# A change to a kernel

A Trainium2 kernel in raw Bass. Each change is traced through the code before it is run; then its result is given, and at the end why.

## The kernel

This version passes the check below.

~~~python
from contextlib import ExitStack
import numpy as np
import concourse.bass as bass
from concourse import mybir
F32 = mybir.dt.float32
F32R = mybir.dt.float32r
I32 = mybir.dt.int32
ACT = mybir.ActivationFunctionType
ALU = mybir.AluOpType
P = 128
D = 128
TABLES = 26
VECS = TABLES + 1
LOOKUPS = 8
LOOK_ROWS = 1000
LOOK_K = 125
LOOK_CH = LOOK_ROWS // LOOK_K
UNIT_CH = LOOK_CH // 2
LOAD_K = LOOK_K // 16 * 16
RAWS = 4
SLOTS = 4
GATHERS = TABLES - LOOKUPS
ROWS = 1 + GATHERS
ROW = 28
HALF = ROW // 2
FOLD = HALF - 1
QUAD = 32
PAIRS = VECS * (VECS - 1) // 2
CHUNKS = 3
CHUNK = PAIRS // CHUNKS
GROUP = 4
GROUPS = -(-ROWS // GROUP)
DVE_GROUPS = (2,)
ACT_GROUPS = (0, 1, 3, 4)
PARTS = LOOKUPS // 2
GRAM_PARTS = tuple(QUAD * n // PARTS for n in range(PARTS + 1))
H1, H2 = 512, 256
def pair_rows(fields):
    vector = [0] + [1 + f for f in fields]
    rows = []
    for i in range(FOLD):
        for p in range(VECS):
            a, b = (p, i + HALF) if p < i + HALF else (i, p - FOLD)
            a, b = sorted((vector[a], vector[b]))
            rows.append(a * VECS - a * (a + 1) // 2 + b - a - 1)
    return np.array(rows)
def build(nc, dense, ids, look_ids, tables, look_tables, w1_dense, w1_pairs, b1, w2, b2, w3,
          fold_mask, identity, row_numbers, out):
    batch = dense.shape[0]
    tiles = batch // P
    pairs = tiles // 2
    assert tiles % 2 == 0 and pairs >= 3 and len(tables) == GATHERS and GROUPS == 5
    PAIR = 2 * P
    with ExitStack() as ctx:
        def sb(name, shape, dt=F32):
            return ctx.enter_context(nc.sbuf_tensor(name, shape, dt))
        def psum(name, shape):
            return ctx.enter_context(nc.psum_tensor(name, shape, F32))
        def sem(name):
            return ctx.enter_context(nc.semaphore(name))
        ids_sb = [sb(f"ids{j}", [P, GATHERS], I32) for j in range(2)]
        vecs = [sb(f"vecs{j}", [P, ROWS, D]) for j in range(2)]
        vecs_T = [sb(f"vecs_T{j}", [D, P, ROW]) for j in range(2)]
        raw = [sb(f"raw{k}", [P, LOOK_CH * D]) for k in range(RAWS)]
        look_hi = sb("look_hi", [LOOK_K, LOOKUPS, LOOK_CH, D], F32R)
        look_lo = sb("look_lo", [LOOK_K, LOOKUPS, LOOK_CH, D], F32R)
        assert LOOKUPS % 2 == 0 and LOOKUPS % SLOTS == 0
        STEP_IDS = LOOKUPS // 2
        step_ids = [sb(f"step_ids{a}", [P, STEP_IDS, PAIR], I32) for a in range(2)]
        onehot = sb("onehot", [LOOK_K, SLOTS, UNIT_CH, PAIR], F32R)
        looked = sb("looked", [D, LOOKUPS, PAIR])
        row_no = sb("row_no", [P, LOOK_CH])
        gram_rows = sb("gram_rows", [P, 2, FOLD, QUAD])
        pair_rows_sb = sb("pair_rows_sb", [P, PAIRS])
        block_ip = pair_rows_sb[:, :].rearrange("p (i m) -> p i m", i=FOLD)
        dense_T = sb("dense_T", [D, PAIR])
        pairs_T = sb("pairs_T", [P, CHUNKS, PAIR])
        h1_T = sb("h1_T", [P, H1 // P, PAIR])
        h2_T = raw[0][:, 0:H2 // P * PAIR].rearrange("p (c b) -> p c b", c=H2 // P)
        y_row = raw[1][0:1, 0:PAIR]
        w1_sb = sb("w1_sb", [P, 1 + CHUNKS, H1])
        w2_sb = sb("w2_sb", [P, H1 // P, H2])
        b2_sb = sb("b2_sb", [P, H2 // P])
        w3_sb = sb("w3_sb", [P, H2 // P])
        ident = sb("ident", [P, P])
        mask = sb("mask", [P, FOLD, FOLD], I32)
        vec_dve = psum("vec_dve", [P, GROUP, P])
        vec_act = [psum(f"vec_act{j}", [P, GROUP, P]) for j in range(2)]
        gram = psum("gram", [P, QUAD, QUAD])
        small = psum("small", [P, 512])
        hid1 = psum("hid1", [P, 2, PAIR])
        look_bank = psum("look_ps", [D, 512])
        look_ps = [look_bank[:, 0:PAIR], vec_dve[:, :, :].rearrange("p v b -> p (v b)")[:, 0:PAIR]]
        pairs_ps = small[:, 0:CHUNKS * P].rearrange("p (c b) -> p c b", c=CHUNKS)
        hid2 = small[:, :].rearrange("p (c b) -> p c b", c=H2 // P)
        y_ps = small[0:1, 0:PAIR]
        hid1_bank = hid1[:, :, :].rearrange("p o b -> p (o b)")
        pairs_end = [bank[:, 0:CHUNKS * P].rearrange("p (c b) -> p c b", c=CHUNKS) for bank in (look_bank, hid1_bank)]
        gram_banks = gram[:, :, :].rearrange("p g n -> p (g n)")
        vec_banks = [bank[:, :, :].rearrange("p v b -> p (v b)") for bank in (*vec_act, vec_dve)]
        hid1_end = [look_bank[:, 0:PAIR], gram_banks[:, 0:PAIR], gram_banks[:, 512:512 + PAIR], vec_banks[0][:, 0:PAIR]]
        hid2_end = [small[:, 0:PAIR], vec_banks[1][:, 0:PAIR]]
        y_end = vec_banks[2][0:1, 0:PAIR]
        def raw_table(f):
            return raw[f % RAWS][0:LOOK_K, :].rearrange("p (c d) -> p c d", c=LOOK_CH)
        w1_dense_raw = raw[0][:, 0:2 * H1].rearrange("p (c n) -> p c n", c=2)
        ids_in = [sem(f"ids_in{j}") for j in range(2)]
        dense_in = [sem(f"dense_in{j}") for j in range(2)]
        gathered = [sem(f"gathered{j}") for j in range(2)]
        gathered_end = [sem(f"gathered_end{q}") for q in range(GROUPS)]
        step_ids_in = [sem(f"step_ids_in{a}") for a in range(2)]
        table_in = [sem(f"table_in{n}") for n in range(LOOKUPS)]
        table_high, table_split = sem("table_high"), sem("table_split")
        w1_dense_in = sem("w1_dense_in")
        onehot_made, onehot_used, looked_up, merged = sem("onehot_made"), sem("onehot_used"), sem("looked_up"), sem("merged")
        gather_begun, fold_begun = sem("gather_begun"), sem("fold_begun")
        half_gram = sem("half_gram")
        ident_in, weights_in, mask_in, row_no_in = sem("ident_in"), sem("weights_in"), sem("mask_in"), sem("row_no_in")
        dve_set, w1d_summed = sem("dve_set"), sem("w1d_summed")
        turned_dve, turned_act = sem("turned_dve"), sem("turned_act")
        copied_dve, copied_act = sem("copied_dve"), sem("copied_act")
        dense_copied = sem("dense_copied")
        gram_ready, gram_turned = sem("gram_ready"), sem("gram_turned")
        half_turned, half_copied, folded = sem("half_turned"), sem("half_copied"), sem("folded")
        pairs_ready, pairs_copied = sem("pairs_ready"), sem("pairs_copied")
        h1_ready, h1_copied = sem("h1_ready"), sem("h1_copied")
        h2_ready, h2_copied = sem("h2_ready"), sem("h2_copied")
        y_ready, y_copied, y_out = sem("y_ready"), sem("y_copied"), sem("y_out")
        def at(n):
            return bass.ds(n * P, P)
        def positive(n):
            return not isinstance(n, int) or n > 0
        FIRST_TURN = 4
        def units(a):
            return [(i, (a * LOOKUPS + i) // 2, (a * LOOKUPS + i) % 2) for i in range(LOOKUPS)]
        with nc.Block() as block:
            @block.sync
            def _(sp):
                def load_ids(t, j, n):
                    if positive(n):
                        sp.wait_ge(gathered[j], 16 * GATHERS * n)
                    sp.dma_start(ids_sb[j][:, :], ids[at(t), :]).then_inc(ids_in[j], 16)
                def load_dense(t, j):
                    if positive(t - 1):
                        sp.wait_ge(turned_act, len(ACT_GROUPS) * (t - 1))
                    sp.dma_start(vecs[j][:, 0, :], dense[at(t), :]).then_inc(dense_in[j], 16)
                def load_step(s, a, pair):
                    if positive(s - 1):
                        sp.wait_ge(onehot_made, LOOKUPS * (s - 1))
                    first = a * LOOKUPS // 2
                    src = look_ids[first:first + STEP_IDS, bass.ds(pair * PAIR, PAIR)]
                    sp.dma_start(step_ids[a][:, :, :],
                                 src.unsqueeze(0).broadcast_to([P, STEP_IDS, PAIR])).then_inc(step_ids_in[a], 16)
                def load_table(f):
                    if f >= RAWS:
                        sp.wait_ge(table_split, f - RAWS + 1)
                    src = look_tables[f].rearrange("(p c) d -> p c d", c=LOOK_CH)
                    for rows in (slice(0, LOAD_K), slice(LOAD_K, LOOK_K)):
                        sp.dma_start(raw_table(f)[rows], src[rows]).then_inc(table_in[f], 16)
                def load_weight(dst, src):
                    sp.dma_start(dst, src).then_inc(weights_in, 16)
                load_ids(0, 0, 0)
                sp.dma_start(row_no[:, :], row_numbers).then_inc(row_no_in, 16)
                load_step(0, 0, 0)
                load_table(0)
                load_ids(1, 1, 0)
                sp.dma_start(ident[:, :], identity).then_inc(ident_in, 16)
                load_table(1)
                load_dense(0, 0)
                load_table(2)
                load_step(1, 1, 0)
                load_dense(1, 1)
                load_table(3)
                sp.dma_start(mask[:, :, :].rearrange("p i q -> p (i q)"), fold_mask).then_inc(mask_in, 16)
                load_weight(b2_sb[:, :], b2)
                load_weight(w3_sb[:, :], w3)
                for f in range(4, LOOKUPS):
                    load_table(f)
                load_step(2, 0, 1)
                load_ids(2, 0, 1)
                load_weight(w1_sb[0:CHUNK, 1:3, :], w1_pairs[0:2 * CHUNK, :].rearrange("(c k) n -> k c n", k=CHUNK))
                load_weight(w1_sb[0:CHUNK, 3, :], w1_pairs[2 * CHUNK:3 * CHUNK, :])
                load_weight(w1_sb[CHUNK:CHUNK + 1, 3, :], b1)
                load_step(3, 1, 1)
                load_dense(2, 0)
                load_ids(3, 1, 1)
                load_weight(w2_sb[:, :, :], w2.rearrange("(c k) n -> k c n", k=P))
                sp.wait_ge(table_split, RAWS + 1)
                sp.dma_start(w1_dense_raw, w1_dense.rearrange("(c k) n -> k c n", k=D)).then_inc(w1_dense_in, 16)
                load_dense(3, 1)
                with sp.Fori(2, pairs) as r:
                    load_step(2 * r, 0, r)
                    load_ids(2 * r, 0, r)
                    load_step(2 * r + 1, 1, r)
                    load_dense(2 * r, 0)
                    load_ids(2 * r + 1, 1, r)
                    load_dense(2 * r + 1, 1)
                sp.wait_ge(y_out, 16 * (pairs + 1))
            @block.gpsimd
            def _(pool):
                def gather(t, j, n, by_group=False):
                    if positive(t - 1):
                        pool.wait_ge(turned_act, len(ACT_GROUPS) * (t - 1))
                    pool.wait_ge(ids_in[j], 16 * n)
                    pool.sem_inc(gather_begun, 1)
                    for k in range(GATHERS):
                        if k == GATHERS // 2 and positive(t - 1):
                            pool.wait_ge(half_gram, t - 1)
                            pool.sem_inc(gather_begun, 1)
                        nc.gpsimd.indirect_dma_start(
                            out=vecs[j][:, 1 + k, :], out_offset=None, in_=tables[k],
                            in_offset=bass.IndirectOffsetOnAxis(ap=ids_sb[j][:, k:k + 1], axis=0),
                        ).then_inc(gathered_end[(1 + k) // GROUP] if by_group else gathered[j], 16)
                gather(0, 0, 1)
                gather(1, 1, 1)
                with pool.Fori(1, pairs - 1) as r:
                    gather(2 * r, 0, r + 1)
                    gather(2 * r + 1, 1, r + 1)
                gather(tiles - 2, 0, pairs)
                gather(tiles - 1, 1, pairs, by_group=True)
            @block.tensor
            def _(pe):
                def turn_group(t, j, q, looked_before):
                    if q in DVE_GROUPS:
                        n = len(DVE_GROUPS) * t + DVE_GROUPS.index(q)
                        bank, ready, copied, free = vec_dve, turned_dve, copied_dve, n
                        pe.wait_ge(looked_up, looked_before)
                    else:
                        k = ACT_GROUPS.index(q)
                        n = len(ACT_GROUPS) * t + k
                        bank, ready, copied, free = vec_act[k % 2], turned_act, copied_act, n - 1
                    if positive(free):
                        pe.wait_ge(copied, free)
                    for v in range(q * GROUP, min(ROWS, (q + 1) * GROUP)):
                        last = nc.tensor.transpose(bank[:, v - q * GROUP, :], vecs[j][:, v, :], ident[:, :])
                    last.then_inc(ready, 1)
                def look_up(s, a, pair, i, turned=0):
                    _, f, half = units(a)[i]
                    bank = look_ps[f % 2]
                    if isinstance(pair, int) and pair == 0 and half == 0:
                        pe.wait_ge(table_split, f + 1)
                    pe.wait_ge(onehot_made, LOOKUPS * s + i + 1)
                    if half == 0 and positive(LOOKUPS * pair + f - 1):
                        pe.wait_ge(looked_up, LOOKUPS * pair + f - 1)
                    if half == 0 and f % 2 == 1 and positive(turned):
                        pe.wait_ge(copied_dve, len(DVE_GROUPS) * turned)
                    for c in range(UNIT_CH):
                        ch = half * UNIT_CH + c
                        nc.tensor.matmul(bank, look_hi[:, f, ch, :], onehot[:, i % SLOTS, c, :],
                                         start=ch == 0, stop=False)
                        last = nc.tensor.matmul(bank, look_lo[:, f, ch, :], onehot[:, i % SLOTS, c, :],
                                                start=False, stop=ch == LOOK_CH - 1)
                    last.then_inc(onehot_used, 1)
                def pairs_out(t, bank=pairs_ps):
                    pe.wait_ge(folded, t + 1)
                    if positive(t):
                        pe.wait_ge(pairs_copied, t)
                    for c in range(CHUNKS):
                        last = nc.tensor.transpose(
                            bank[0:CHUNK, c, :],
                            pair_rows_sb[:, c * CHUNK:(c + 1) * CHUNK], ident[:, :])
                    last.then_inc(pairs_ready, 1)
                def layer1_operands(o):
                    cols = slice(o * P, (o + 1) * P)
                    operands = [(w1_sb[:, 0, cols], dense_T[:, :])]
                    for c in range(CHUNKS):
                        k = CHUNK + (c == CHUNKS - 1)
                        operands.append((w1_sb[0:k, 1 + c, cols], pairs_T[0:k, c, :]))
                    return operands
                def layer2_operand(o, c):
                    return w2_sb[:, c, o * P:(o + 1) * P], h1_T[:, c, :]
                def layer1(m, half):
                    if half == 0:
                        pe.wait_ge(pairs_copied, 2 * m + 2)
                        pe.wait_ge(dense_copied, 2 * m + 2)
                    if half == 1:
                        pe.wait_ge(h1_copied, 2 * m + 1)
                    for o in range(2):
                        for c, operand in enumerate(layer1_operands(2 * half + o)):
                            last = nc.tensor.matmul(hid1[:, o, :], *operand, start=c == 0, stop=c == CHUNKS)
                    last.then_inc(h1_ready, 1)
                def layer2_begin(m, t):
                    pe.wait_ge(h1_copied, 2 * m + 1)
                    pe.wait_ge(pairs_copied, t)
                    for c in range(H1 // P // 2):
                        nc.tensor.matmul(hid2[:, 0, :], *layer2_operand(0, c), start=c == 0, stop=False)
                def layer2_end(m):
                    pe.wait_ge(h1_copied, 2 * m + 2)
                    for o in range(H2 // P):
                        for c in range(H1 // P // 2 if o == 0 else 0, H1 // P):
                            last = nc.tensor.matmul(hid2[:, o, :], *layer2_operand(o, c),
                                                 start=c == 0, stop=c == H1 // P - 1)
                    last.then_inc(h2_ready, 1)
                def layer2(m, t):
                    layer2_begin(m, t)
                    layer2_end(m)
                def layer3(m):
                    pe.wait_ge(h2_copied, m + 1)
                    for c in range(H2 // P):
                        last = nc.tensor.matmul(y_ps, w3_sb[:, c:c + 1], h2_T[:, c, :],
                                                start=c == 0, stop=c == H2 // P - 1)
                    last.then_inc(y_ready, 1)
                def gram_part(j, part):
                    for g in range(GRAM_PARTS[part], GRAM_PARTS[part + 1]):
                        for s in range(P // QUAD):
                            v = vecs_T[j][:, s * QUAD + g, :]
                            last = nc.tensor.matmul(
                                gram[s * QUAD:s * QUAD + VECS, g, 0:2 * FOLD], v[:, 0:VECS],
                                v.rearrange("d (h n) -> d h n", h=2)[:, :, 0:FOLD], start=True, stop=True)
                    return last
                def turn_rows(t, j, pair, looked_before):
                    pe.wait_ge(dense_in[j], 16 * (pair + 1))
                    pe.wait_ge(gathered[j], 16 * GATHERS * (pair + 1))
                    for q in range(GROUPS):
                        turn_group(t, j, q, looked_before)
                def wait_for_vecs(t):
                    pe.wait_ge(copied_dve, len(DVE_GROUPS) * (t + 1))
                    pe.wait_ge(copied_act, len(ACT_GROUPS) * (t + 1))
                    pe.wait_ge(merged, t + 1)
                    if positive(t):
                        pe.wait_ge(gram_turned, t)
                def tile(t, j, pair, first=False, mlp=True, look=True):
                    def unit(i):
                        if look:
                            look_up(t + 2, j, pair + 1, i, t + 1)
                    if not first:
                        ahead = LOOKUPS // 2 * (t + 2) if look else LOOKUPS * pairs
                        turn_rows(t, j, pair, ahead)
                        pairs_out(t - 1)
                    if not look:
                        wait_for_vecs(t)
                        for part in range(PARTS):
                            last = gram_part(j, part)
                        last.then_inc(gram_ready, 1)
                        layer1(pair - 1, 0)
                        return
                    for i in range(4):
                        unit(i)
                    if mlp and j == 0:
                        layer1(pair - 1, 0)
                    if mlp and j == 1:
                        layer2(pair - 1, t)
                    wait_for_vecs(t)
                    for part in range(PARTS // 2):
                        last = gram_part(j, part)
                    last.then_inc(half_gram, 1)
                    unit(4)
                    unit(5)
                    if mlp and j == 0:
                        layer1(pair - 1, 1)
                    if mlp and j == 1:
                        layer3(pair - 1)
                    unit(6)
                    unit(7)
                    for part in range(PARTS // 2, PARTS):
                        last = gram_part(j, part)
                    last.then_inc(gram_ready, 1)
                pe.wait_ge(ident_in, 16)
                pe.wait_ge(dve_set, 3)
                for i in range(LOOKUPS):
                    if i == FIRST_TURN:
                        turn_rows(0, 0, 0, FIRST_TURN // 2)
                    look_up(0, 0, 0, i, 1 if i >= FIRST_TURN else 0)
                for i in range(LOOKUPS):
                    look_up(1, 1, 0, i, 1)
                tile(0, 0, 0, first=True, mlp=False)
                tile(1, 1, 0, mlp=False)
                pe.wait_ge(w1d_summed, 1)
                pe.wait_ge(weights_in, 6 * 16)
                with pe.Fori(1, pairs - 1) as r:
                    tile(2 * r, 0, r)
                    tile(2 * r + 1, 1, r)
                tile(tiles - 2, 0, pairs - 1, look=False)
                last = tiles - 1
                pe.wait_ge(dense_in[1], 16 * pairs)
                for q in range(GROUPS):
                    if q == 3:
                        pairs_out(last - 1, bank=pairs_end[0])
                        layer1(pairs - 2, 1)
                    first, end = max(1, q * GROUP), min(ROWS, (q + 1) * GROUP)
                    pe.wait_ge(gathered_end[q], 16 * (end - first))
                    turn_group(last, 1, q, LOOKUPS * pairs)
                layer2_begin(pairs - 2, last - 1)
                wait_for_vecs(last)
                for part in range(PARTS):
                    end = gram_part(1, part)
                end.then_inc(gram_ready, 1)
                layer2_end(pairs - 2)
                pairs_out(last, bank=pairs_end[1])
                pe.wait_ge(dense_copied, tiles)
                pe.wait_ge(gram_turned, tiles)
                pe.wait_ge(pairs_copied, last)
                end_ops = [layer1_operands(o) for o in range(H1 // P)]
                for o in range(H1 // P):
                    nc.tensor.matmul(hid1_end[o], *end_ops[o][0], start=True, stop=False)
                layer3(pairs - 2)
                pe.wait_ge(pairs_copied, tiles)
                for o in range(H1 // P):
                    for c in range(1, 1 + CHUNKS):
                        end = nc.tensor.matmul(hid1_end[o], *end_ops[o][c], start=False, stop=c == CHUNKS)
                    end.then_inc(h1_ready, 1)
                pe.wait_ge(y_copied, pairs - 1)
                for c, o in ((0, 0), (0, 1), (1, 0), (1, 1), (2, 0), (3, 0), (2, 1), (3, 1)):
                    if o == 0:
                        pe.wait_ge(h1_copied, 2 * (pairs - 1) + c + 1)
                    end = nc.tensor.matmul(hid2_end[o], *layer2_operand(o, c), start=c == 0, stop=c == H1 // P - 1)
                    if c == H1 // P - 1:
                        end.then_inc(h2_ready, 1)
                for c in range(H2 // P):
                    pe.wait_ge(h2_copied, pairs - 1 + c + 1)
                    end = nc.tensor.matmul(y_end, w3_sb[:, c:c + 1], h2_T[:, c, :],
                                           start=c == 0, stop=c == H2 // P - 1)
                end.then_inc(y_ready, 1)
            def copy_group(engine_copy, bank, j, q):
                lo, hi = q * GROUP, min(ROWS, (q + 1) * GROUP)
                return engine_copy(vecs_T[j][:, :, lo:hi].rearrange("d b v -> d v b"), bank[:, 0:hi - lo, :])
            @block.vector
            def _(dve):
                def turn(t):
                    dve.wait_ge(gram_ready, t + 1)
                    nc.vector.transpose(gram_rows[:, :, :, :].rearrange("p h n m -> p (h n m)"),
                                        gram[:, :, 0:2 * FOLD].rearrange("p g n -> p n g")).then_inc(gram_turned, 1)
                    dve.wait_ge(gram_turned, t + 1)
                    if positive(t):
                        dve.wait_ge(pairs_ready, t)
                    nc.vector.tensor_copy(block_ip, gram_rows[:, 1, :, 0:VECS]).then_inc(half_copied, 1)
                    dve.wait_ge(half_copied, t + 1)
                    dve.sem_inc(fold_begun, 1)
                    nc.vector.copy_predicated(block_ip[:, :, HALF:VECS], mask[:, :, :],
                                              gram_rows[:, 0, :, 1:HALF]).then_inc(folded, 1)
                def copy(t, j, k):
                    dve.wait_ge(turned_dve, len(DVE_GROUPS) * t + k + 1)
                    copy_group(nc.vector.tensor_copy, vec_dve, j, DVE_GROUPS[k]).then_inc(copied_dve, 1)
                def make_unit(s, a, i, f, half):
                    if positive(LOOKUPS * s + i + 1 - SLOTS):
                        dve.wait_ge(onehot_used, LOOKUPS * s + i + 1 - SLOTS)
                    for c in range(UNIT_CH):
                        ch = half * UNIT_CH + c
                        last = nc.vector.tensor_scalar(
                            onehot[:, i % SLOTS, c, :], step_ids[a][0:LOOK_K, f - a * LOOKUPS // 2, :],
                            row_no[0:LOOK_K, ch:ch + 1], None, ALU.is_equal)
                    last.then_inc(onehot_made, 1)
                def take_low(f):
                    dve.wait_ge(table_high, f + 1)
                    nc.vector.tensor_tensor(look_lo[:, f, :, :], raw_table(f), look_hi[:, f, :, :].bitcast(F32),
                                            ALU.subtract).then_inc(table_split, 1)
                def tile(t, j, pair, first=False, look=True):
                    made = units(j)
                    def unit(i):
                        if look:
                            make_unit(t + 2, j, *made[i])
                    if look:
                        dve.wait_ge(step_ids_in[j], 16 * (pair + 2))
                    for i in range(3):
                        unit(i)
                    if not first:
                        turn(t - 1)
                        copy(t, j, 0)
                    for i in range(3, LOOKUPS):
                        unit(i)
                nc.vector.memset(gram[:, 0:16, :], 0.0).then_inc(dve_set, 1)
                nc.vector.memset(gram[:, 16:32, :], 0.0).then_inc(dve_set, 1)
                nc.vector.memset(pairs_T[96:P, CHUNKS - 1, :], 1.0).then_inc(dve_set, 1)
                dve.wait_ge(row_no_in, 16)
                for s in range(2):
                    dve.wait_ge(step_ids_in[s], 16)
                    for i, f, half in units(s):
                        if s == 0 and i == FIRST_TURN + 2:
                            copy(0, 0, 0)
                        make_unit(s, s, i, f, half)
                        if half == 1:
                            take_low(f)
                tile(0, 0, 0, first=True)
                dve.wait_ge(w1_dense_in, 16)
                nc.vector.tensor_tensor(w1_sb[:, 0, :], w1_dense_raw[:, 0, :], w1_dense_raw[:, 1, :],
                                        ALU.add).then_inc(w1d_summed, 1)
                dve.wait_ge(mask_in, 16)
                tile(1, 1, 0)
                with dve.Fori(1, pairs - 1) as r:
                    tile(2 * r, 0, r)
                    tile(2 * r + 1, 1, r)
                tile(tiles - 2, 0, pairs - 1, look=False)
                last = tiles - 1
                turn(last - 1)
                copy(last, 1, 0)
                def turn_half(h):
                    return nc.vector.transpose(gram_rows[:, h, :, :].rearrange("p n m -> p (n m)"),
                                               gram[:, :, h * FOLD:(h + 1) * FOLD].rearrange("p g n -> p n g"))
                dve.wait_ge(gram_ready, tiles)
                turn_half(1).then_inc(half_turned, 1)
                turn_half(0).then_inc(gram_turned, 1)
                dve.wait_ge(gram_turned, tiles)
                dve.wait_ge(half_copied, tiles)
                dve.sem_inc(fold_begun, 1)
                nc.vector.copy_predicated(block_ip[:, :, HALF:VECS], mask[:, :, :],
                                          gram_rows[:, 0, :, 1:HALF]).then_inc(folded, 1)
            @block.scalar
            def _(act):
                def copy(t, j, k):
                    bank = vec_act[k % 2]
                    act.wait_ge(turned_act, len(ACT_GROUPS) * t + k + 1)
                    if k == 0 and positive(t - 1):
                        act.wait_ge(dense_copied, t - 1)
                    copy_group(nc.scalar.copy, bank, j, ACT_GROUPS[k]).then_inc(copied_act, 1)
                def copy_dense(t, j, copied):
                    act.wait_ge(copied_act, copied)
                    nc.scalar.copy(dense_T[:, j * P:(j + 1) * P], vecs_T[j][:, :, 0]).then_inc(dense_copied, 1)
                def copy_pairs(t, j, bank=pairs_ps):
                    act.wait_ge(pairs_ready, t + 1)
                    nc.scalar.copy(pairs_T[0:CHUNK, :, j * P:(j + 1) * P], bank[0:CHUNK, :, :]).then_inc(pairs_copied, 1)
                def relu1(m, half):
                    act.wait_ge(h1_ready, 2 * m + half + 1)
                    nc.scalar.activation(h1_T[:, 2 * half:2 * half + 2, :], hid1[:, :, :], ACT.Relu).then_inc(h1_copied, 1)
                def relu2(m):
                    act.wait_ge(h2_ready, m + 1)
                    nc.scalar.activation(h2_T[:, 0, :], hid2[:, 0, :], ACT.Relu, bias=b2_sb[:, 0:1])
                    nc.scalar.activation(h2_T[:, 1, :], hid2[:, 1, :], ACT.Relu,
                                         bias=b2_sb[:, 1:2]).then_inc(h2_copied, 1)
                def result(m, bank=y_ps):
                    act.wait_ge(y_ready, m + 1)
                    act.wait_ge(y_out, 16 * (m + 1))
                    nc.scalar.copy(y_row, bank).then_inc(y_copied, 1)
                    act.wait_ge(y_copied, m + 1)
                    act.dma_start(out[0:1, bass.ds(m * PAIR, PAIR)], y_row).then_inc(y_out, 16)
                def take_looked(s, a, pair, i):
                    _, f, half = units(a)[i]
                    if half == 1:
                        if f == 0 and positive(pair):
                            act.wait_ge(merged, 2 * pair)
                        act.wait_ge(onehot_used, LOOKUPS * s + i + 1)
                        nc.scalar.copy(looked[:, f, :], look_ps[f % 2]).then_inc(looked_up, 1)
                def merge(t, j, pair):
                    act.wait_ge(looked_up, LOOKUPS * (pair + 1))
                    nc.scalar.copy(vecs_T[j][:, :, ROWS:VECS].rearrange("d b v -> d v b"),
                                   looked[:, :, j * P:(j + 1) * P]).then_inc(merged, 1)
                def copies(t, j):
                    for k in range(len(ACT_GROUPS)):
                        copy(t, j, k)
                def dense_pair(pair):
                    copy_dense(2 * pair, 0, len(ACT_GROUPS) * 2 * pair + 1)
                    copy_dense(2 * pair + 1, 1, len(ACT_GROUPS) * (2 * pair + 1) + 1)
                def tile(t, j, pair, first=False, mlp=True, look=True):
                    def unit(i):
                        if look:
                            take_looked(t + 2, j, pair + 1, i)
                    if j == 0:
                        merge(t, 0, pair)
                    if not first:
                        copies(t, j)
                        copy_pairs(t - 1, 1 - j)
                    if j == 0:
                        merge(t + 1, 1, pair)
                    else:
                        dense_pair(pair)
                    for i in range(4):
                        unit(i)
                    if mlp and j == 0:
                        relu1(pair - 1, 0)
                    if mlp and j == 1:
                        relu2(pair - 1)
                    unit(4)
                    unit(5)
                    if mlp and j == 0 and look:
                        relu1(pair - 1, 1)
                    if mlp and j == 1:
                        result(pair - 1)
                    unit(6)
                    unit(7)
                def take_high(f):
                    act.wait_ge(table_in[f], 2 * 16)
                    nc.scalar.copy(look_hi[:, f, :, :], raw_table(f)).then_inc(table_high, 1)
                act.sem_inc(y_out, 16)
                ahead = LOOKUPS // 2
                for k in range(ahead):
                    take_high(k)
                for s in range(2):
                    for i, f, half in units(s):
                        if s == 0 and i == FIRST_TURN:
                            copies(0, 0)
                        take_looked(s, s, 0, i)
                        if half == 1 and f + ahead < LOOKUPS:
                            take_high(f + ahead)
                tile(0, 0, 0, first=True, mlp=False)
                act.wait_ge(dve_set, 3)
                act.wait_ge(weights_in, 6 * 16)
                tile(1, 1, 0, mlp=False)
                with act.Fori(1, pairs - 1) as r:
                    tile(2 * r, 0, r)
                    tile(2 * r + 1, 1, r)
                tile(tiles - 2, 0, pairs - 1, look=False)
                last = tiles - 1
                copy(last, 1, 0)
                copy(last, 1, 1)
                relu1(pairs - 2, 1)
                copy(last, 1, 2)
                copy(last, 1, 3)
                copy_pairs(last - 1, 0, pairs_end[0])
                dense_pair(pairs - 1)
                act.wait_ge(half_turned, 1)
                act.wait_ge(pairs_ready, last)
                nc.scalar.copy(block_ip, gram_rows[:, 1, :, 0:VECS]).then_inc(half_copied, 1)
                relu2(pairs - 2)
                copy_pairs(last, 1, pairs_end[1])
                result(pairs - 2)
                for o in range(H1 // P):
                    act.wait_ge(h1_ready, 2 * (pairs - 1) + o + 1)
                    nc.scalar.activation(h1_T[:, o, :], hid1_end[o], ACT.Relu).then_inc(h1_copied, 1)
                for o in range(H2 // P):
                    act.wait_ge(h2_ready, pairs - 1 + o + 1)
                    nc.scalar.activation(h2_T[:, o, :], hid2_end[o], ACT.Relu, bias=b2_sb[:, o:o + 1]).then_inc(h2_copied, 1)
                result(pairs - 1, y_end)
def kernel(**inputs):
    import concourse.bacc as bacc
    from concourse.bass_utils import run_bass_kernel_spmd
    nc = bacc.Bacc("TRN2", target_bir_lowering=False, num_devices=1)
    w1 = np.asarray(inputs["W_top1"])
    dense = np.ascontiguousarray(inputs["r_dense_proj"])
    ids = np.asarray(inputs["ids"])
    small = [f for f in range(TABLES) if inputs[f"tbl_{f}"].shape[0] == LOOK_ROWS][:LOOKUPS]
    large = [f for f in range(TABLES) if f not in small]
    arrays = {
        "dense": dense,
        "ids": np.ascontiguousarray(ids[:, large]),
        "look_ids": np.ascontiguousarray(ids[:, small].T),
        "w1_dense": np.ascontiguousarray(np.concatenate([w1[0:D], w1[D + PAIRS:]], axis=0)),
        "w1_pairs": np.ascontiguousarray(w1[D:D + PAIRS][pair_rows(large + small)]),
        "b1": np.ascontiguousarray(np.asarray(inputs["b_top1"]).reshape(1, H1)),
        "w2": np.ascontiguousarray(inputs["W_top2"]),
        "b2": np.ascontiguousarray(np.asarray(inputs["b_top2"]).reshape(H2 // P, P).T),
        "w3": np.ascontiguousarray(np.asarray(inputs["W_top3"]).reshape(H2 // P, P).T),
        "fold_mask": np.ascontiguousarray(np.broadcast_to(
            np.triu(np.ones((FOLD, FOLD), np.int32)).reshape(1, -1), (P, FOLD * FOLD))),
        "identity": np.eye(P, dtype=np.float32),
        "row_numbers": np.arange(P * LOOK_CH, dtype=np.float32).reshape(P, LOOK_CH),
    }
    for f in range(TABLES):
        arrays[f"tbl_{f}"] = np.ascontiguousarray(inputs[f"tbl_{f}"])
    ap = {name: nc.dram_tensor(name, a.shape, mybir.dt.from_np(a.dtype), kind="ExternalInput").ap()
          for name, a in arrays.items()}
    out = nc.dram_tensor("y", (1, dense.shape[0]), F32, kind="ExternalOutput").ap()
    build(nc, ap["dense"], ap["ids"], ap["look_ids"], [ap[f"tbl_{f}"] for f in large],
          [ap[f"tbl_{f}"] for f in small], ap["w1_dense"], ap["w1_pairs"], ap["b1"], ap["w2"], ap["b2"],
          ap["w3"], ap["fold_mask"], ap["identity"], ap["row_numbers"], out)
    r = run_bass_kernel_spmd(nc, [arrays], core_ids=[0])
    return r.results[0]["y"].reshape(dense.shape[0], 1)
~~~

## The check

Each version is built for the chip and then run in the instruction-level simulator with its race detector on. The run must end, and the outputs must be finite and agree with the reference within bounds. A version can fail by a data race, a semaphore race, a deadlock, NaN or inf, wrong values, a read of memory that it has not written, or a refusal by the build. The simulator fills memory that was never written with NaN and refuses most reads of bytes that still belong to an earlier tile.

## Change 1, to the kernel above

~~~diff
--- before.py
+++ after.py
@@ -11,14 +11,15 @@
 D = 128
 TABLES = 26
 VECS = TABLES + 1
-LOOKUPS = 8
+LOOKUPS = 10
 LOOK_ROWS = 1000
 LOOK_K = 125
 LOOK_CH = LOOK_ROWS // LOOK_K
 UNIT_CH = LOOK_CH // 2
 LOAD_K = LOOK_K // 16 * 16
-RAWS = 4
-SLOTS = 4
+RAWS = 3
+SLOTS = 5
+HALF_UNITS = LOOKUPS // 2
 GATHERS = TABLES - LOOKUPS
 ROWS = 1 + GATHERS
 ROW = 28
@@ -334,7 +335,7 @@
                         last.then_inc(gram_ready, 1)
                         layer1(pair - 1, 0)
                         return
-                    for i in range(4):
+                    for i in range(HALF_UNITS):
                         unit(i)
                     if mlp and j == 0:
                         layer1(pair - 1, 0)
@@ -344,14 +345,14 @@
                     for part in range(PARTS // 2):
                         last = gram_part(j, part)
                     last.then_inc(half_gram, 1)
-                    unit(4)
-                    unit(5)
+                    for i in range(HALF_UNITS, HALF_UNITS + 2):
+                        unit(i)
                     if mlp and j == 0:
                         layer1(pair - 1, 1)
                     if mlp and j == 1:
                         layer3(pair - 1)
-                    unit(6)
-                    unit(7)
+                    for i in range(HALF_UNITS + 2, LOOKUPS):
+                        unit(i)
                     for part in range(PARTS // 2, PARTS):
                         last = gram_part(j, part)
                     last.then_inc(gram_ready, 1)
@@ -552,20 +553,20 @@
                         merge(t + 1, 1, pair)
                     else:
                         dense_pair(pair)
-                    for i in range(4):
+                    for i in range(HALF_UNITS):
                         unit(i)
                     if mlp and j == 0:
                         relu1(pair - 1, 0)
                     if mlp and j == 1:
                         relu2(pair - 1)
-                    unit(4)
-                    unit(5)
+                    for i in range(HALF_UNITS, HALF_UNITS + 2):
+                        unit(i)
                     if mlp and j == 0 and look:
                         relu1(pair - 1, 1)
                     if mlp and j == 1:
                         result(pair - 1)
-                    unit(6)
-                    unit(7)
+                    for i in range(HALF_UNITS + 2, LOOKUPS):
+                        unit(i)
                 def take_high(f):
                     act.wait_ge(table_in[f], 2 * 16)
                     nc.scalar.copy(look_hi[:, f, :, :], raw_table(f)).then_inc(table_high, 1)
~~~

### Trace

1. The diff, in order.
- Constants: `LOOKUPS` 8 to 10, `RAWS` 4 to 3, `SLOTS` 4 to 5, new `HALF_UNITS` = 5. These alter `raw`, `look_hi`, `look_lo`, `step_ids`, `onehot`, `looked`, `vecs`, `ids_sb`, `GATHERS` (16), `ROWS` (17), the number of `table_in` semaphores, and every count formed from `LOOKUPS`.
- Tensor `tile`: units 0-4, then 5-6, then 7-9.
- Scalar `tile`: the same split.

2. Space, in bytes per partition. `ids_sb` 128, `vecs` 17408, `vecs_T` 28672, `raw` 12288, `look_hi` and `look_lo` 81920, `step_ids` 10240, `onehot` 20480, `looked` 10240, `row_no` 32, `gram_rows` 3328, `pair_rows_sb` 1404, `dense_T` 1024, `pairs_T` 3072, `h1_T` 4096, `w1_sb` 8192, `w2_sb` 4096, `b2_sb` and `w3_sb` 16, `ident` 512, `mask` 676. The sum is 207824. The Trainium skill's SBUF page leaves about 208 KiB usable, so about 5,000 bytes remain. It fits.

3. Shapes. `GROUPS` = ceil(17/4) = 5, so the build assert holds; 10 % 2 and 10 % 5 are 0. The last group holds only row 16. The end gathers for k = 0..15 use `(1 + k) // GROUP` = 0..4 with counts 3, 4, 4, 4, 1, matching `16 * (end - first)`. `vecs_T[:, :, ROWS:VECS]` is 10 wide, as is `looked`. `len(tables) == GATHERS` needs ten tables of 1000 rows; the input shapes are not printed.

4. Units of step 1: `units(1)` gives f = 5..9, halves 0, 1 alternating. f = 5 is odd, so a step now starts in `vec_dve`. Can it meet row transposes there? `look_up` waits `copied_dve` for `turned` = t + 1 when f is odd, and `turn_group` waits `looked_up` for 5 * (t + 2), the full earlier total. The successor in either bank waits `LOOKUPS * pair + f - 1`, and 10 is even, so parity persists across pairs. Closed.

5. One-hot slots: unit 5 writes slot 0 after `onehot_used` reaches 5 + 1 - 5 = 1. Step 1 unit 0 waits for 6, which frees slot 0 from unit 5. A middle step s starts with a wait for 10s - 4, again the former slot 0 unit. The ring is sound.

6. Does the prologue deadlock with three raw buffers? Scalar first takes tables 0-4. Table 3 needs `table_split` 1 and table 4 needs 2; Vector reaches both after units 1 and 3, with no `onehot_used` wait. Table 5 needs split 3: unit 5 needs one used unit, which Tensor supplies.
Scalar's `take_high(6)` comes after f = 1 is looked up and needs split 4, which lies behind Vector's `copy(0, 0, 0)` before unit 6. Tensor at i = 4 has `looked_up` 2, passes q = 0, 1, 2 and increments `turned_dve`; only q = 3 waits on `copied_act`. Vector therefore copies, makes units 6 and 7 with four used, and reaches split 4. Scalar then performs `copies(0, 0)` and Tensor resumes.
Table 7 needs split 5 (unit 9, five used), table 8 needs split 6 (step 1 unit 1, seven used), and table 9 needs split 7 (step 1 unit 3, nine used). Each is met. No cycle.

7. Steady order. Scalar takes f = 0 and 1 within units 0-4, then `relu1`, matching Tensor's `layer1`; Tensor's unit 5 finishes f = 2, which Scalar takes before its second relu. At unit 8 Tensor needs the lookup from two tables earlier, already taken at unit 5. Unit 4 opening an accumulation before `layer1` is harmless, since `hid1`, `small` and `gram` are other tensors than the lookup banks. The two engines agree.

8. Reuse of `raw` by tables. `raw_table(f)` uses `f % 3`: buffer 0 holds tables 0, 3, 6, 9; buffer 1 holds 1, 4, 7; buffer 2 holds 2, 5, 8. `load_table(9)` waits for `table_split` 9 - 3 + 1 = 7, so table 6 is finished. Correct between tables.

9. Reuse of `raw` by others. `w1_dense_raw = raw[0][:, 0:2 * H1]` covers all 1024 floats of buffer 0. Its load is guarded by `sp.wait_ge(table_split, RAWS + 1)`, now 4. With the old constants buffer 0 held tables 0 and 4, and split 5 meant table 4 was done. Now the last tenant is table 9, done only at split 10. Is there another wait on the sync queue that covers it?

10. Waits between `load_table(9)` and that DMA:
- `load_step(2, 0, 1)`: `onehot_made` 10.
- `load_ids(2, 0, 1)`: `gathered[0]` 256.
- `load_step(3, 1, 1)`: `onehot_made` 20.
- `load_dense(2, 0)`: `turned_act` 4, reached by tile 0's rows.
- `load_ids(3, 1, 1)`: `gathered[1]` 256.
- `table_split` 4, already passed through the 7 of table 9.
The strongest is `onehot_made` 20. Vector's loop runs `make_unit(s, s, i, f, half)` and only then `if half == 1: take_low(f)`. The twentieth increment thus precedes `take_low(9)`, which waits for `table_high` 10 and reads `raw_table(9)` in buffer 0. That read increments `table_split` to 10, on which nothing before the DMA waits.

11. Could gathers or the tensor work order it indirectly? `gather(1, 1, 1)` depends only on its ids. `turned_act` 4 comes from turning rows in step 0. Neither depends on the tenth `take_low`. So the DMA write of `raw[0]`, partitions 0-127 and all 4096 bytes, is unordered with Vector's read of partitions 0-124. Reads by `take_high(9)` are better placed: step 1 unit 9 needs `onehot_used` 15, whose f = 7 lookup needs `looked_up` 6, signalled by a later Scalar copy. That does not help the Vector read.

12. Later users: `h2_T` in `raw[0]` is written after `w1d_summed` reaches Tensor and the hidden layers. `y_row` in `raw[1]` comes well after tables 1, 4 and 7. Neither adds a nearer fault.

13. Weighing: the build fits and the prologue makes progress. The missing order on buffer 0 is present on every schedule, though the several DMA issues in between may leave the values intact in time. A race detector is expected to report the `w1_dense` load against `take_low(9)` before any wrong value is compared. Lesser risks are the unseen table count and small space margin. The forecast is a data race.

Verdict before the run: it fails with a data race (chance of passing: 6 in 100).

### Result

The version failed with a data race.

~~~text
RaceCondition: Single-core race (core 0)
WRITE(raw0) without proper synchronization with prior op READ(raw0) which is DVE instruction #94, but this WRITE is only synchronized with DVE instructions through #93. The current op is SDMA packets on HWDGE queue of SP (qSPDynamicHW) engines 0,1,2,3,4,5,6,7,8,9,10,11,12,13,14,15 (#40 on engine 0).
Prior Instruction I-2416 : DVE TensorTensor wait:S[table_high]>=10 out=[dt.float32r@look_lo_set+9216:[[10240, 125], [1, 1024]]] in=[dt.float32@raw0_set:[[1024, 125], [1, 1024]], dt.float32@look_hi_set+9216:[[10240, 125], [1, 1024]]] op=AluOpType.subtract  update:S[table_split]++1
Current Instruction I-105 :  SP DMACopy wait:S[table_split]>=4 out=[dt.float32@raw0_set:[[1024, 128], [512, 2], [1, 512]]] in=[dt.float32@w1_dense_set:[[512, 128], [65536, 2], [1, 512]]] queue=qSPDynamicHW mode=Copy oob_is_err=True cce_op=AluOpType.bypass single_packet=False ant_dge_precooked=True  update:S[w1_dense_in]+=16
~~~

## Trying a fix

Steps 9 to 11 found this fault. DVE #94, I-2416, reads raw0 for table 9 behind `table_high` 10; I-105, the w1_dense load, overwrites raw0 after `table_split` 4 and is ordered only through DVE #93. It must wait for split 10, formed from the last tenant of buffer 0.

~~~diff
--- before.py
+++ after.py
@@ -187,5 +187,5 @@
                 load_ids(3, 1, 1)
                 load_weight(w2_sb[:, :, :], w2.rearrange("(c k) n -> k c n", k=P))
-                sp.wait_ge(table_split, RAWS + 1)
+                sp.wait_ge(table_split, (LOOKUPS - 1) // RAWS * RAWS + 1)
                 sp.dma_start(w1_dense_raw, w1_dense.rearrange("(c k) n -> k c n", k=D)).then_inc(w1_dense_in, 16)
                 load_dense(3, 1)
~~~

The wait becomes 9 // 3 * 3 + 1 = 10, so `take_low(9)` has read `raw[0]`, and through `table_high` 10 so has Scalar. Every table and both first step loads are issued earlier on the sync queue, so split 10 needs nothing behind the wait and no deadlock follows. `h2_T` and `y_row` come after `w1d_summed`. No space changes. The remaining risk is a fault that the first one hid in the steady loop or the tail. Chance of passing: 91 in 100.

The patched version passed the check.

The pass confirms that split 10 orders the load of `w1_dense` after the last read of `raw[0]`, and the check finds no second fault behind the race; the patched version was not run on a chip. The patch cures the fault with no excess order. It gives up only the overlap of that load with `take_low(9)`. The queued `load_dense(3, 1)` loses none, since it waits for `turned_act` 8, which Tensor reaches only after its own wait for `table_split` 10 in `look_up`. Borrowing `raw[2]` after split 9 would be another place, untried.

## Why change 1 failed

A borrower of a buffer may write it only when every earlier read of it is ordered before the write, here by a wait that the reader's increment satisfies or through a chain of such waits. The rule comes from the code's rotation, `raw[f % RAWS]`, and the race detector. Before the change, tables 0 and 4 shared `raw[0]`, and `RAWS + 1` was 5, the split of table 4.

A chip is exposed too: no semaphore holds the DMA back until that read is done, so `look_lo` for table 9 could be computed from weights. Timing may hide it.

The trace in hindsight. Steps 9 to 11 decided it, and they hold.

One side claim in step 6 is false: "only q = 3 waits on `copied_act`". Group q = 4 waits too, for 2, since its k is 3 and `free` is 2; q = 3 waits for 1. The absence of a cycle stands, because Vector's copy needs only q = 2.

Step 3 rested on unprinted table shapes and step 2 left a margin of about 5,000 bytes; the failing version built and ran to the race, which settles both. The patched version shares that layout and those counts, and its pass bears out the steps that found the prologue and the steady loop free of a deadlock.

To carry over. When a change alters the number of rotating buffers or of items passed through them, recompute for each later borrower of a buffer which item is its last tenant and whether the waits ahead of the borrower's write, directly or through a chain, reach that item's final read.
